# A change to a kernel

A Trainium2 kernel in raw Bass. Each change is traced through the code before it is run; then its result is given, and at the end why.

## The inputs

The reference program's inputs, by name, type and shape:

~~~text
x: float32 [2, 512, 128]
ctx_768: float32 [2, 32, 96]
mask_BxS_bf0: bool [2, 512]
mask_BxS2_bf0: bool [2, 32]
L0_xattn_ln1_w: float32 [128]
L0_xattn_ln1_b: float32 [128]
L0_xattn_qkv_w: float32 [128, 384]
L0_xattn_qkv_b: float32 [384]
L0_xattn_proj_w: float32 [128, 128]
L0_xattn_proj_b: float32 [128]
L0_xattn_ln2_w: float32 [128]
L0_xattn_ln2_b: float32 [128]
L0_xattn_q_w: float32 [128, 128]
L0_xattn_q_b: float32 [128]
L0_xattn_k_w: float32 [96, 128]
L0_xattn_k_b: float32 [128]
L0_xattn_v_w: float32 [96, 128]
L0_xattn_v_b: float32 [128]
L0_xattn_out_w: float32 [128, 128]
L0_xattn_out_b: float32 [128]
L0_xattn_ln3_w: float32 [128]
L0_xattn_ln3_b: float32 [128]
L0_xattn_mlp1_w: float32 [128, 512]
L0_xattn_mlp1_b: float32 [512]
L0_xattn_mlp2_w: float32 [512, 128]
L0_xattn_mlp2_b: float32 [128]
L1_xattn_Wq1: float32 [128, 1024]
L1_xattn_Wk1: float32 [128, 1024]
L1_xattn_Wv1: float32 [128, 1024]
L1_xattn_Wo1: float32 [1024, 128]
L1_xattn_bo1: float32 [128]
L1_xattn_Wq2: float32 [128, 1024]
L1_xattn_Wk2: float32 [96, 1024]
L1_xattn_Wv2: float32 [96, 1024]
L1_xattn_Wo2: float32 [1024, 128]
L1_xattn_bo2: float32 [128]
L1_xattn_Wp: float32 [128, 1024]
L1_xattn_bp: float32 [1024]
L1_xattn_W2: float32 [512, 128]
L1_xattn_b2: float32 [128]
L1_xattn_g1: float32 [128]
L1_xattn_be1: float32 [128]
L1_xattn_g2: float32 [128]
L1_xattn_be2: float32 [128]
L1_xattn_g3: float32 [128]
L1_xattn_be3: float32 [128]
L2_xattn_wq1: float32 [1024, 128]
L2_xattn_wk1: float32 [1024, 128]
L2_xattn_wv1: float32 [1024, 128]
L2_xattn_wo1: float32 [128, 1024]
L2_xattn_bo1: float32 [128]
L2_xattn_wq2: float32 [1024, 128]
L2_xattn_wk2: float32 [1024, 96]
L2_xattn_wv2: float32 [1024, 96]
L2_xattn_wo2: float32 [128, 1024]
L2_xattn_bo2: float32 [128]
L2_xattn_w_geglu: float32 [1024, 128]
L2_xattn_b_geglu: float32 [1024]
L2_xattn_w_ffout: float32 [128, 512]
L2_xattn_b_ffout: float32 [128]
L2_xattn_ln1_g: float32 [128]
L2_xattn_ln1_b: float32 [128]
L2_xattn_ln2_g: float32 [128]
L2_xattn_ln2_b: float32 [128]
L2_xattn_ln3_g: float32 [128]
L2_xattn_ln3_b: float32 [128]
L3_xattn_n1_w: float32 [128]
L3_xattn_n1_b: float32 [128]
L3_xattn_n2_w: float32 [128]
L3_xattn_n2_b: float32 [128]
L3_xattn_n3_w: float32 [128]
L3_xattn_n3_b: float32 [128]
L3_xattn_q1_w: float32 [128, 1024]
L3_xattn_k1_w: float32 [128, 1024]
L3_xattn_v1_w: float32 [128, 1024]
L3_xattn_o1_w: float32 [1024, 128]
L3_xattn_o1_b: float32 [128]
L3_xattn_q2_w: float32 [128, 1024]
L3_xattn_k2_w: float32 [96, 1024]
L3_xattn_v2_w: float32 [96, 1024]
L3_xattn_o2_w: float32 [1024, 128]
L3_xattn_o2_b: float32 [128]
L3_xattn_ff1_w: float32 [128, 1024]
L3_xattn_ff1_b: float32 [1024]
L3_xattn_ff2_w: float32 [512, 128]
L3_xattn_ff2_b: float32 [128]
~~~

## The kernel

This version passes the check below. Parts that the changes do not touch are left out, as marked.

~~~python
import concourse.bass as bass
from concourse import mybir
from contextlib import ExitStack
B, T, C = 2, 512, 128
NT = B * T // 128
TB = T // 128
S, CE = 32, 96
H = 16
D0 = C // H
D = 64
HID = 512
FC = HID // 128
G0 = 4
NG = H // G0
TURNS = H // 2
LOOP_LAYERS = 3
ROW_MASK, ROW_MAX = 3 * D0, 3 * D0 + 1
BIG = 1e30
class Steps:
    def __init__(self, engine, semaphore):
        self.engine, self.semaphore, self.base, self.n = engine, semaphore, 0, 0
    def add(self, instruction):
        instruction.then_inc(self.semaphore, 1)
        self.n += 1
    def wait(self):
        self.engine.wait_ge(self.semaphore, self.base + self.n)
    def enter(self, index, per_turn):
        kept = (self.base, self.n, per_turn)
        self.base, self.n = self.base + self.n + index * per_turn, 0
        return kept
    def leave(self, kept, turns):
        base, n, per_turn = kept
        assert self.n == per_turn, (self.n, per_turn)
        self.base, self.n = base, n + turns * per_turn
def decoder_stack_kernel(nc, x_in, ctx_t, tgt_mask, enc_mask, consts, w0_qk, w0, wk0, vec0, rows0,
                         w_attn, w_ctx, w_cross, w_ff, vec, rows, out):
    f32, f32r, bf16, u8 = mybir.dt.float32, mybir.dt.float32r, mybir.dt.bfloat16, mybir.dt.uint8
    ALU = mybir.AluOpType
    ACT = mybir.ActivationFunctionType
    X = mybir.AxisListType.X
    EPS = 1e-5
    SCALE0 = float(D0) ** -0.5
    SCALE = float(D) ** -0.5
# ... lines 44 to 46 left out
    with ctx:
        def sb(name, shape, dt=f32):
            return ctx.enter_context(nc.sbuf_tensor(name, shape, dt))
        def sem(name):
            return ctx.enter_context(nc.semaphore(name))
# ... lines 52 to 65 left out
        ident_bf = sb("ident_bf", [128, 128], bf16)
        tri_bf = sb("tri_bf", [128, 128], bf16)
# ... lines 68 to 85 left out
        QX = sb("QX", [128, 4, T], f32r)
        KX = sb("KX", [128, 4, T], f32r)
        KB = sb("KB", [128, 4, T], f32r)
        QB = sb("QB", [128, 4, T], f32r)
        V = sb("V", [128, B, TB, C])
# ... lines 91 to 110 left out
        OS = V[:, 0, :, :].rearrange("p t c -> p (t c)")
        QH, KH, QX0 = QX[:, 0, :], QX[:, 1, :], QX[:, 2, :]
        KX0, QM = KX[:, 0:2, :], KX[:, 2:4, :]
# ... lines 114 to 138 left out
        ps = ctx.enter_context(nc.psum_tensor("ps", [128, 8, 512], f32))
        consts_loaded, x_loaded, masks_loaded = sem("consts_loaded"), sem("x_loaded"), sem("masks_loaded")
        w0_loaded, wqk_loaded = sem("w0_loaded"), sem("wqk_loaded")
# ... lines 142 to 151 left out
        q0_ready, q0_hi, q0_done = sem("q0_ready"), sem("q0_hi"), sem("q0_done")
        k0_ready, k0_hi = sem("k0_ready"), sem("k0_hi")
        d0_ready, d0_max = sem("d0_ready"), sem("d0_max")
        m0_ready, m0_done = sem("m0_ready"), sem("m0_done")
        s0_ready, s0_exp, s0_masked = sem("s0_ready"), sem("s0_exp"), sem("s0_masked")
        vg_done, o0_ready, o0_copied = sem("vg_done"), sem("o0_ready"), sem("o0_copied")
        o0_turned, o0_done = sem("o0_turned"), sem("o0_done")
# ... lines 159 to 175 left out
        ATTN, CROSS, FF = range(3)
        UNITS = H * B
        UNITS0 = NG * B
        LAST = TURNS - 1
        def half_nth(L, part, b):
            return (L * 3 + part) * B + b + 1
        def nth(l, i, k, per, e):
            return (l * UNITS + i * 4 + k) * per + e + 1
        def qk_nth(l, i, k, per=1, e=0):
            return nth(l, i, k, per, e) + 2 * per
        def couple_nth(l, i, b):
            return (l * TURNS + i) * B + b + 1
        def pairs_nth(l, i):
            return (l * TURNS + i) * 2 + 2
        def of_pair(i, n):
            if isinstance(i, int):
                return wa[:, i, n * C:(n + 1) * C]
            return wa[:, bass.ds(i, 1), n * C:(n + 1) * C].rearrange("p a n -> p (a n)")
        def score_bank(n):
            return (0, 1, 6, 7)[n % 4]
        def rows_of(b):
            return slice(b * TB, (b + 1) * TB)
        def cols_of(b):
            return slice(b * T, (b + 1) * T)
        @block.sync
        def _(sp):
            sp.dma_start(cst[:, :], consts).then_inc(consts_loaded, 16)
            sp.dma_start(v0[:, :], vec0).then_inc(consts_loaded, 16)
            sp.dma_start(ctxT[:, :], ctx_t).then_inc(w0_loaded, 16)
            sp.dma_start(wkv0[:, :], wk0).then_inc(w0_loaded, 16)
            sp.dma_start(wl0[:, :], w0).then_inc(w0_loaded, 16)
            sp.dma_start(r0[:, :, :], rows0.partition_broadcast(128)).then_inc(w0_loaded, 16)
            sp.dma_start(wqk[:, :], w0_qk[0, :, :]).then_inc(wqk_loaded, 16)
            def layer_loads(l, first):
                layer = bass.ds(l, 1)
# ... lines 211 to 216 left out
                if first:
                    sp.wait_ge(o0_ready, UNITS0)
                else:
                    sp.wait_ge(op_ready, l * TURNS * B)
                sp.dma_start(wa[:, :, :], w_attn[layer, :, :].rearrange("a p (i n) -> (a p) i n", i=TURNS))\
# ... lines 222 to 228 left out
            with sp.Fori(1, NG) as g:
                sp.wait_ge(q0_done, g * B)
                sp.dma_start(wqk[:, :], w0_qk[bass.ds(g, 1), :, :].rearrange("a p n -> (a p) n"))\
                  .then_inc(wqk_loaded, 16)
            layer_loads(0, True)
            with sp.Fori(1, LOOP_LAYERS) as l:
# ... lines 235 to 240 left out
        def _(pool):
# ... lines 242 to 262 left out
            def inverse_std(L, part, halves=range(B)):
                for b in halves:
                    pool.wait_ge(ln_var, half_nth(L, part, b))
                    steps.add(pool.tensor_tensor(veps[:, rows_of(b)], mv[:, rows_of(b), 1], eps[:, rows_of(b)],
                                                 ALU.add))
                    steps.wait()
                    pool.tensor_tensor(rstd[:, rows_of(b)], veps[:, rows_of(b)], mhalf[:, rows_of(b)], ALU.pow)\
                        .then_inc(ln_rstd, 1)
            def add_bias(L, part, row):
                for b in range(B):
                    pool.wait_ge(ln_xhat, half_nth(L, part, b))
                    pool.tensor_tensor(x[:, rows_of(b), :], x[:, rows_of(b), :],
                                       row.unsqueeze(1).to_broadcast([128, TB, C]), ALU.add).then_inc(bias_added, 1)
            def normalise_cross(L):
                for n in range(NT):
                    pool.wait_ge(c_rec, L * NT + n + 1)
                    p = Pc[:, n % 2, :].rearrange("p (h s) -> p h s", s=S)
                    pool.tensor_tensor(p, p, crec[:, n % 2, :].unsqueeze(2).to_broadcast([128, H, S]),
                                       ALU.mult).then_inc(c_norm, 1)
                    if n == NT - 2:
                        inverse_std(L, FF, (0,))
                inverse_std(L, FF, (1,))
            def zero_diagonal(u, b):
                for t in range(TB):
                    pool.wait_ge(s0_exp, (u * TB + t) * 2 + 2)
                    pool.wait_ge(pad_written, u * TB + t + 1)
                    pool.tensor_tensor(pool_pad[:, :], mhalf[:, 0:1], mhalf[:, 0:1], ALU.add)\
                        .then_inc(pad_written, 1)
                    blk = P0[:, b, :, t * T + t * 128:t * T + (t + 1) * 128]
                    pool.affine_select(out=blk, in_=blk, compare_op=ALU.is_ge, fill=0.0, base=0,
                                       pattern=[[0, G0], [1, 128]], channel_multiplier=-1).then_inc(s0_masked, 1)
            inverse_std(0, ATTN)
            pool.wait_ge(w0_loaded, 64)
# ... lines 296 to 327 left out
        def _(act):
            for b in range(B):
                act.dma_start(x[:, rows_of(b), :], x_dram[:, rows_of(b), :]).then_inc(x_loaded, 16)
            def finish_ln(L, part, scale, bias, l=None, halves=range(B)):
                for b in halves:
                    act.wait_ge(ln_turned, half_nth(L, part, b))
                    act.activation(hT[:, cols_of(b)], ps[:, 6 + b, :], ACT.Identity, bias=bias, scale=scale)\
                       .then_inc(ln_hT, 1)
                    if l is not None:
                        act.activation(hTh[:, cols_of(b)], ps[:, 6 + b, :], ACT.Identity, bias=bias, scale=scale)\
                           .then_inc(ln_hi, 1)
            def turn_out(L, n):
                act.wait_ge(ct_ready, L * NT + n + 1)
                if n >= 2:
                    act.wait_ge(co_ready, L * NT + n - 1)
                act.activation(P2T[:, n % 2, :, :].rearrange("p j t -> p (j t)"), ps[:, 2 + n % 2, :],
                               ACT.Copy).then_inc(ct_done, 1)
            def cross_act(L, scale, ff_scale, ff_bias):
                for n in range(NT):
                    act.wait_ge(c_sub, L * NT + n + 1)
                    if n >= 2:
                        act.wait_ge(ct_ready, L * NT + n - 1)
                    act.activation(Pc[:, n % 2, :], Ec[:, n % 2, :], ACT.Exp, scale=scale).then_inc(c_exp, 1)
                    if n >= 1:
                        turn_out(L, n - 1)
                turn_out(L, NT - 1)
                finish_ln(L, FF, ff_scale, ff_bias, halves=(0,))
# ... lines 355 to 367 left out
            def q_hi(u):
                act.wait_ge(q0_ready, u + 1)
                act.activation(QH[:, :], ps[:, 4, :], ACT.Identity, bias=wqk[:, 256:257]).then_inc(q0_hi, 1)
            def k_hi(u):
                act.wait_ge(k0_ready, u + 1)
                act.activation(KH[:, :], ps[:, 5, :], ACT.Identity, bias=wqk[:, 257:258]).then_inc(k0_hi, 1)
            def exps0(u, b, t):
                for j2 in range(2):
                    act.wait_ge(s0_ready, (u * TB + t) * 2 + j2 + 1)
                    act.activation(P0[:, b, 2 * j2:2 * j2 + 2, t * T + t * 128:(t + 1) * T],
                                   ps[:, 2 + 2 * j2:4 + 2 * j2, 0:T - t * 128], ACT.Exp, scale=SCALE0)\
                       .then_inc(s0_exp, 1)
            def sums_out(u):
                act.wait_ge(o0_ready, u + 1)
                act.activation(OS, ps[:, 7, :], ACT.Copy).then_inc(o0_copied, 1)
            def unit0_act(u, b, first=False, more=True):
                for t in range(TB):
                    exps0(u, b, t)
                if not first:
                    sums_out(u - 1)
                if more:
                    q_hi(u + 2)
                    k_hi(u + 2)
            for u in range(2):
                q_hi(u)
                k_hi(u)
            unit0_act(0, 0, first=True)
            unit0_act(1, 1)
            with act.Fori(1, NG - 1) as g:
                for b in range(B):
                    unit0_act(g * B + b, b)
            for b in range(B):
                unit0_act(UNITS0 - B + b, b, more=False)
            sums_out(UNITS0 - 1)
            for b in range(B):
                act.wait_ge(ot0_ready, b + 1)
                act.activation(OT0[:, cols_of(b)], ps[:, b, :], ACT.Copy).then_inc(ot0_done, 1)
            finish_ln(0, CROSS, v0[:, 2:3], v0[:, 3:4])
            cross_act(0, SCALE0, v0[:, 4:5], v0[:, 5:6])
            for b in range(B):
                for j in range(FC):
                    n = b * FC + j
                    if n == 2:
# ... lines 411 to 415 left out
            with act.Fori(0, LOOP_LAYERS) as l:
                def weights_hi(i, n):
                    act.activation(Wh[:, n, :], of_pair(i, n), ACT.Copy).then_inc(w_hi, 1)
# ... lines 419 to 421 left out
                for n, dst in enumerate((K2b, V2b)):
                    act.wait_ge(kv2_ready, 1 + l * 2 + n + 1)
                    for e in range(2):
                        half = slice(64 * e, 64 * e + 64)
                        ins = act.activation(
                            dst[half, :, :, e * S:(e + 1) * S].rearrange("p j b s -> p (j b) s"),
# ... lines 428 to 442 left out
                def halves(e):
                    return slice(64 * e, 64 * e + 64), slice(64 - 64 * e, 128 - 64 * e)
                def q_hi_parts(i, k, slot):
                    act.wait_ge(qk_ready, qk_nth(l, i, k))
                    for e in range(2):
                        own = halves(e)[0]
                        act.activation(QX[own, slot + e, :], ps[own, 6, :], ACT.Copy)
                        act.activation(QB[own, slot + e, :], ps[own, 6, :], ACT.Copy).then_inc(qk_hi, 1)
                def k_hi_parts(i, k, slot):
                    act.wait_ge(qk_ready, qk_nth(l, i, k))
                    for e in range(2):
                        own, other = halves(e)
                        act.activation(KX[own, slot + e, :], ps[own, 6, :], ACT.Copy)
                        act.activation(KX[other, slot + e, :], ps[own, 6, :], ACT.Copy).then_inc(qk_hi, 1)
                def v_out(i, b):
                    act.wait_ge(v_ready, couple_nth(l, i, b))
                    act.activation(V[:, b, :, :].rearrange("p t c -> p (t c)"), ps[:, 6, :], ACT.Copy)\
                       .then_inc(v_done, 1)
                def exps(i, k, e):
                    act.wait_ge(s_ready, nth(l, i, k, 2, e))
                    act.activation(Pt[:, k, 2 * e:2 * e + 2, :], ps[:, 2 * e:2 * e + 2, :], ACT.Exp,
                                   scale=SCALE).then_inc(s_exp, 1)
                def sums_out(i, b):
                    act.wait_ge(o_ready, couple_nth(l, i, b))
                    act.activation(Os, ps[:, 7, :], ACT.Copy).then_inc(o_copied, 1)
                def unit(i, k, first=False):
                    more = not (i is LAST and k >= 2)
                    if k == 3:
# ... lines 471 to 507 left out
        def _(dve):
            steps = Steps(dve, dve_step)
            def ln_stats(L, part, b, x_ready, x_nth):
                dve.wait_ge(x_ready, x_nth)
                for n in range(b * TB, (b + 1) * TB):
                    ins = dve.bn_stats(stats[:, n, :], x[:, n, :])
                steps.add(ins)
                steps.wait()
                dve.memset(dve_pad[:, :], 0.0)
                for n in range(b * TB, (b + 1) * TB):
                    ins = dve.bn_aggr(mv[:, n, :], stats[:, n, :])
                ins.then_inc(ln_var, 1)
            def ln_normalise(L, part, b):
                dve.wait_ge(ln_rstd, half_nth(L, part, b))
                for n in range(b * TB, (b + 1) * TB):
                    ins = dve.tensor_scalar(xhat[:, n, :], x[:, n, :], mv[:, n, 0:1], rstd[:, n:n + 1],
                                            ALU.subtract, ALU.mult)
                ins.then_inc(ln_xhat, 1)
            def layer_norm(L, part, x_ready, x_nth):
                for b in range(B):
                    ln_stats(L, part, b, x_ready, x_nth(b))
                for b in range(B):
                    ln_normalise(L, part, b)
            def cross_dve(L):
                def softmax(n):
                    dve.wait_ge(c_ready, L * NT + n + 1)
                    sc = ps[:, score_bank(n), :].rearrange("p (h s) -> p h s", s=S)
                    steps.add(dve.tensor_reduce(cmax[:, n % 2, :], sc, X, ALU.max))
                    steps.wait()
                    if n >= 2:
                        dve.wait_ge(c_exp, L * NT + n - 1)
                    dve.tensor_tensor(Ec[:, n % 2, :].rearrange("p (h s) -> p h s", s=S), sc,
                                      cmax[:, n % 2, :].unsqueeze(2).to_broadcast([128, H, S]),
                                      ALU.subtract).then_inc(c_sub, 1)
                def sums(n):
                    dve.wait_ge(c_exp, L * NT + n + 1)
                    steps.add(dve.tensor_reduce(csum[:, n % 2, :],
                                                Pc[:, n % 2, :].rearrange("p (h s) -> p h s", s=S), X, ALU.add))
                    steps.wait()
                    if n >= 2:
                        dve.wait_ge(c_norm, L * NT + n - 1)
                    dve.reciprocal(crec[:, n % 2, :], csum[:, n % 2, :]).then_inc(c_rec, 1)
                def add_out(n):
                    dve.wait_ge(bias_added, half_nth(L, CROSS, n // TB))
                    dve.wait_ge(co_ready, L * NT + n + 1)
                    dve.tensor_tensor(x[:, n, :], ps[:, 4 + n % 2, 0:C], x[:, n, :], ALU.add).then_inc(c_added, 1)
# ... lines 554 to 568 left out
            def ff_out(L):
                for b in range(B):
                    dve.wait_ge(bias_added, half_nth(L, FF, b))
                    dve.wait_ge(fo_ready, L * B + b + 1)
                    dve.tensor_tensor(x[:, rows_of(b), :], ps[:, 4 + b, :].rearrange("p (t c) -> p t c", c=C),
                                      x[:, rows_of(b), :], ALU.add).then_inc(ff_added, 1)
                    ln_stats(L + 1, ATTN, b, ff_added, L * B + b + 1)
            dve.wait_ge(consts_loaded, 32)
            dve.tensor_copy(ident_bf[:, :], ident).then_inc(bf_done, 1)
            dve.tensor_copy(tri_bf[:, :], tri).then_inc(bf_done, 1)
            layer_norm(0, ATTN, x_loaded, lambda b: 32)
            dve.wait_ge(zeroed, 5)
            for t in range(TB):
                dve.memset(pick[32 * t:32 * t + 1, t, :], 1.0).then_inc(setup_done, 1)
            dve.wait_ge(masks_loaded, 48)
            dve.tensor_scalar(tmr[:, :, :], tm8[:, :, :], -BIG, None, ALU.mult).then_inc(masks_done, 1)
            steps.add(dve.tensor_scalar(keep[:, :], km8[:, :], -1.0, 1.0, ALU.mult, ALU.add))
            steps.add(dve.tensor_scalar(em[:, :, :], em8[:, :, :], -BIG, None, ALU.mult))
# ... lines 587 to 601 left out
            for b in range(B):
# ... lines 603 to 609 left out
                for t in range(TB):
                    n = b * TB + t
                    dve.tensor_scalar(Vaug[:, n, :, 0:D0], Vaug[:, n, :, 0:D0], keep[:, n:n + 1], None, ALU.mult)
                    ins = dve.tensor_copy(Vaug[:, n, :, D0], keep[:, n:n + 1].to_broadcast([128, H]))
                ins.then_inc(v0_done, 1)
            for b in range(B):
                dve.wait_ge(qb_ready, b + 1)
                steps.add(dve.tensor_tensor(cross_bias[:, b, :].rearrange("p (h s) -> p h s", s=S),
                                            ps[0:1, 6 + b, :].rearrange("p (h s) -> p h s", s=S),
                                            em[:, b, :].unsqueeze(1).to_broadcast([1, H, S]), ALU.add))
                steps.wait()
                dve.tensor_scalar(cross_bias[:, b, :], cross_bias[:, b, :], poison[:, 2 * B + b:2 * B + b + 1], None,
                                  ALU.add).then_inc(cross_bias_done, 1)
            def rests(u, parity):
                dve.wait_ge(q0_hi, u + 1)
                steps.add(dve.tensor_scalar(Qt[:, :], ps[:, 4, :], wqk[:, 256:257], tQ, ALU.add, ALU.mult))
                dve.wait_ge(k0_hi, u + 1)
                steps.add(dve.tensor_scalar(Kt[:, :], ps[:, 5, :], wqk[:, 257:258], tK, ALU.add, ALU.mult))
                steps.wait()
                dve.scalar_tensor_tensor(out=KX0[:, parity, :], in0=KH[:, :].bitcast(f32), scalar=sK, in1=Kt[:, :],
                                         op0=ALU.mult, op1=ALU.add)
            def q_part(u):
                dve.scalar_tensor_tensor(out=QX0[:, :], in0=QH[:, :].bitcast(f32), scalar=sQ, in1=Qt[:, :],
                                         op0=ALU.mult, op1=ALU.add).then_inc(q0_done, 1)
            mcol0_heads = mcol0[:, :, :].rearrange("p t (j r) -> p t j r", r=32)
            def maxima0(u):
                for t in range(TB):
                    for j2 in range(2):
                        dve.wait_ge(d0_ready, (u * TB + t) * 2 + j2 + 1)
                        dve.tensor_reduce(mcol0_heads[:, t, 2 * j2:2 * j2 + 2, ROW_MAX],
                                          ps[:, 2 * j2:2 * j2 + 2, 0:(t + 1) * 128],
                                          X, ALU.max, negate=True).then_inc(d0_max, 1)
            def outputs0(u, heads, cols, b):
                dve.wait_ge(o0_turned, u + 1)
                o = ps[:, 7, :].rearrange("p (t j d) -> p t j d", j=G0, d=32)
                r = rden0[:, b, :].rearrange("p (t j) -> p t j", j=G0)
                steps.add(dve.reciprocal(r, o[:, :, :, D0]))
                steps.wait()
                for t in range(TB):
                    ins = dve.tensor_tensor(O0[:, b * TB + t, cols].rearrange("p (j d) -> p j d", d=D0),
                                            o[:, t, :, 0:D0], r[:, t, :].unsqueeze(2).to_broadcast([128, G0, D0]),
                                            ALU.mult)
                ins.then_inc(o0_done, 1)
            def values_of(u, g, b):
                if isinstance(u, int) and u < 2:
                    pass
                else:
                    dve.wait_ge(o0_ready, u - 1)
                for t in range(TB):
                    ins = dve.tensor_copy(Vg[:, b, t, :, 0:D0 + 1], Vaug[:, b * TB + t, heads_at(g), :])
                ins.then_inc(vg_done, 1)
            def heads_at(g):
                return bass.ds(g * G0, G0)
            def cols_at(g):
                return bass.ds(g * (G0 * D0), G0 * D0)
            def unit0(g, b, last=False, normalise=True):
                u = g * B + b
                if not last:
                    rests(u + 1, (b + 1) % 2)
                dve.wait_ge(m0_ready, u + 1)
                dve.tensor_tensor(QM[:, b, :], ps[:, 6, :], QX0[:, :].bitcast(f32), ALU.add).then_inc(m0_done, 1)
                if not last:
                    dve.wait_ge(m0_done, u + 1)
                    q_part(u + 1)
                if normalise:
                    outputs0(u - 2, heads_at(g - 1), cols_at(g - 1), b)
                values_of(u, g, b)
                if not last:
                    maxima0(u + 1)
            dve.wait_ge(setup_done, 12)
            dve.wait_ge(wqk_loaded, 16)
            rests(0, 0)
            q_part(0)
            maxima0(0)
            unit0(0, 0, normalise=False)
            unit0(0, 1, normalise=False)
            with dve.Fori(1, NG - 1) as g:
                kept = steps.enter(g - 1, 6)
                unit0(g, 0)
                unit0(g, 1)
                steps.leave(kept, NG - 2)
            unit0(NG - 1, 0)
            unit0(NG - 1, 1, last=True)
            for b in range(B):
                outputs0(UNITS0 - B + b, heads_at(NG - 1), cols_at(NG - 1), b)
            for b in range(B):
                dve.wait_ge(bias_added, half_nth(0, ATTN, b))
# ... lines 697 to 702 left out
            with dve.Fori(0, LOOP_LAYERS) as l:
                kept_l = steps.enter(l, 3 * B + 2 * NT)
                def weights_lo(i, n):
                    dve.wait_ge(w_hi, pairs_nth(l, i) - 1 + n)
                    dve.tensor_tensor(Wl[:, n, :], of_pair(i, n), Wh[:, n, :].bitcast(f32),
                                      ALU.subtract).then_inc(w_lo, 1)
# ... lines 709 to 717 left out
                def lo_parts(i, k, slot):
                    dve.wait_ge(qk_hi, qk_nth(l, i, k, 2, 1))
                    for e in range(2):
                        own, other = slice(64 * e, 64 * e + 64), slice(64 - 64 * e, 128 - 64 * e)
                        if k % 2 == 0:
                            ins = dve.tensor_tensor(QX[other, slot + e, :], ps[own, 6, :],
                                                    QX[own, slot + e, :].bitcast(f32), ALU.subtract)
                        else:
                            ins = dve.tensor_tensor(KB[own, slot + e, :], ps[own, 6, :],
                                                    KX[own, slot + e, :].bitcast(f32), ALU.subtract)
                    ins.then_inc(qk_lo, 1)
                def maximum(i, k, t):
                    dve.wait_ge(d_ready, nth(l, i, k, TB, t))
                    dve.tensor_reduce(mcol[:, t:t + 1], ps[:, 4 + t % 2, :], X, ALU.max, negate=True)\
                       .then_inc(d_max, 1)
                def inverse_sums(i, b):
                    dve.wait_ge(l_ready, couple_nth(l, i, b))
                    dve.reciprocal(Lr, ps[:, 5, 0:2 * 128]).then_inc(l_rec, 1)
                def normalise(i, b):
                    dve.wait_ge(o_copied, couple_nth(l, i, b))
                    dve.wait_ge(l_spread, couple_nth(l, i, b))
                    dve.tensor_tensor(On, ps[:, 7, :], Os, ALU.mult).then_inc(o_norm, 1)
                def add_output(i, b):
                    dve.wait_ge(op_ready, couple_nth(l, i, b))
                    dve.tensor_tensor(x[:, rows_of(b), :], ps[:, 7, :].rearrange("p (t c) -> p t c", c=C),
                                      x[:, rows_of(b), :], ALU.add).then_inc(o_done, 1)
                def unit(i, k, first=False, last=False):
                    e = k % 2
                    before = (i, 0) if k >= 2 else None if first else (i - 1, 1)
# ... lines 747 to 801 left out
        def _(pe):
            def turn_ln(L, part, halves=range(B)):
                for b in halves:
                    pe.wait_ge(ln_xhat, half_nth(L, part, b))
                    for t in range(TB):
                        mm = pe.transpose(ps[:, 6 + b, t * 128:(t + 1) * 128], xhat[:, b * TB + t, :], ident)
                    mm.then_inc(ln_turned, 1)
            def cross_pe(L, with_bias):
                def scores(n):
                    b = n // TB
                    if n == 0:
# ... lines 813 to 822 left out
                def turn(n):
                    pe.wait_ge(c_norm, L * NT + n + 1)
                    if n >= 2:
                        pe.wait_ge(ct_done, L * NT + n - 1)
                    for j in range(4):
                        mm = pe.transpose(ps[:, 2 + n % 2, j * 128:(j + 1) * 128], Pc[:, n % 2, j * 128:(j + 1) * 128],
                                          ident)
                    mm.then_inc(ct_ready, 1)
                def outs(n):
                    pe.wait_ge(ct_done, L * NT + n + 1)
                    if n >= 2:
                        pe.wait_ge(c_added, L * NT + n - 1)
                    for j in range(4):
                        mm = pe.matmul(ps[:, 4 + n % 2, 0:C], P2T[:, n % 2, j, :], Um[:, n // TB, j, :],
                                       start=j == 0, stop=j == 3)
                    mm.then_inc(co_ready, 1)
# ... lines 839 to 852 left out
                def outs(b):
                    pe.wait_ge(*used(b * FC + FC - 1))
                    for t in range(TB):
                        for j in range(FC):
                            mm = pe.matmul(ps[:, 4 + b, t * C:(t + 1) * C], uT[:, b, j, t * 128:(t + 1) * 128],
                                           w_out[:, j, :], start=j == 0, stop=j == FC - 1)
                    mm.then_inc(fo_ready, 1)
                def hid(n):
                    b, j = n // FC, n % FC
                    if j == 0:
                        pe.wait_ge(ln_hT, half_nth(L, FF, b))
                    if n >= 2:
                        pe.wait_ge(*used(n - 2))
                    for bank, w in hidden(n, j):
                        mm = pe.matmul(ps[:, bank, :], w, hT[:, cols_of(b)], start=True, stop=True)
                    mm.then_inc(f_ready, 1)
# ... lines 869 to 893 left out
            for b in range(B):
                for j in range(4):
                    mm = pe.matmul(ps[:, 4 + b, j * C:(j + 1) * C], Pc[:, b, j * 128:(j + 1) * 128], w0_out,
                                   start=True, stop=True)
                mm.then_inc(u_ready, 1)
            def q_proj(b):
                pe.matmul(ps[:, 4, :], wqk[:, 0:128], hT[:, cols_of(b)], start=True, stop=True).then_inc(q0_ready, 1)
            def k_proj(b):
                pe.matmul(ps[:, 5, :], wqk[:, 128:256], hT[:, cols_of(b)], start=True, stop=False)
                pe.matmul(ps[:, 5, :], onehot[:, :], tmr[:, b, :], start=False, stop=True).then_inc(k0_ready, 1)
            def row_max_scores(u, b, t, j2, first=False):
                if t == 0 and j2 == 0:
                    pe.wait_ge(q0_done, u + 1)
                elif t == 0:
                    if not first:
                        pe.wait_ge(s0_exp, u * TB * 2 - 1)
                else:
                    pe.wait_ge(d0_max, (u * TB + t) * 2 + j2 - 1)
                w = (t + 1) * 128
                for j in (2 * j2, 2 * j2 + 1):
                    rows_j = slice(32 * j, 32 * j + 32)
                    pe.matmul(ps[:, j, 0:w], QX0[rows_j, t * 128:w], KX0[rows_j, b, 0:w], start=True, stop=False)
                    mm = pe.matmul(ps[:, j, w - 128:w], ident_bf[:, :], tri_bf[:, :], start=False, stop=True)
                mm.then_inc(d0_ready, 1)
            def turn_maxima(u, t):
                if t < TB - 1:
                    pe.wait_ge(d0_max, (u * TB + t) * 2 + 2)
                mm = pe.transpose(ps[:, 6, t * 128:(t + 1) * 128], mcol0[:, t, :], ident)
                if t == TB - 1:
                    mm.then_inc(m0_ready, 1)
            def turned_scores(u, b, t, fresh):
                for j2 in range(2):
                    if not (fresh and t == 0):
                        pe.wait_ge(s0_exp, (u * TB + t) * 2 + j2 - 1)
                    for jj in range(2):
                        rows_j = slice(32 * (2 * j2 + jj), 32 * (2 * j2 + jj) + 32)
                        mm = pe.matmul(ps[:, 2 + 2 * j2 + jj, 0:T - t * 128], KX0[rows_j, b, t * 128:(t + 1) * 128],
                                       QM[rows_j, b, t * 128:T], start=True, stop=True)
                    mm.then_inc(s0_ready, 1)
            def weighted0(b, s):
                for j in range(G0):
                    mm = pe.matmul(ps[32 * j:32 * j + 32, 7, s * 128:T], Vg[:, b, s, j, :],
                                   P0[:, b, j, s * T + s * 128:(s + 1) * T], start=s == 0, stop=s == TB - 1)
                return mm
            def turn_sums(u):
                pe.wait_ge(o0_copied, u + 1)
                for t in range(TB):
                    mm = pe.transpose(ps[:, 7, t * 128:(t + 1) * 128], OS[:, t * 128:(t + 1) * 128], ident)
                mm.then_inc(o0_turned, 1)
            def maxima_and_projections(u, b, project=True, next_group=None, first=False, before=True):
                for n in range(2 * TB):
                    t, j2 = n // 2, n % 2
                    row_max_scores(u, b, t, j2, first)
                    if j2 == 1 and t > 0:
                        turn_maxima(u, t - 1)
                    if before and n == 1:
                        weighted0(b, 2)
                    if before and n == 3:
                        weighted0(b, 3).then_inc(o0_ready, 1)
                    if before and n == 7:
                        turn_sums(u - 2)
                    if project and n == 5:
                        if next_group is not None:
                            pe.wait_ge(wqk_loaded, next_group * 16 + 16)
                        if not first:
                            pe.wait_ge(s0_exp, u * TB * 2)
                        q_proj((b + 1) % 2)
                    if project and n == 6:
                        k_proj((b + 1) % 2)
            def unit0(u, b, first=False, last=False, project=True, next_group=None):
                pe.wait_ge(d0_max, (u + 1) * TB * 2)
                turn_maxima(u, TB - 1)
                pe.wait_ge(m0_done, u + 1)
                turned_scores(u, b, 0, first)
                for t in range(1, TB):
                    turned_scores(u, b, t, False)
                    if not first and t == 1:
                        pe.wait_ge(s0_masked, u * TB)
                        pe.wait_ge(vg_done, u)
                        if not (isinstance(u, int) and u < 2):
                            pe.wait_ge(o0_done, u - 1)
                        weighted0((b + 1) % 2, 0)
                    if not first and t == 3:
                        weighted0((b + 1) % 2, 1)
                if not last:
                    maxima_and_projections(u + 1, (b + 1) % 2, project, next_group, before=not first)
                else:
                    weighted0((b + 1) % 2, 2)
                    weighted0((b + 1) % 2, 3).then_inc(o0_ready, 1)
            pe.wait_ge(bf_done, 2)
            pe.wait_ge(masks_done, 1)
            pe.wait_ge(setup_done, 12)
            pe.wait_ge(cross_bias_done, B)
            pe.wait_ge(g_done, B)
            pe.wait_ge(v0_done, B)
            pe.wait_ge(u_done, B)
            pe.wait_ge(wqk_loaded, 16)
            q_proj(0)
            k_proj(0)
            maxima_and_projections(0, 0, first=True, before=False)
            unit0(0, 0, first=True, next_group=1)
            unit0(1, 1)
            with pe.Fori(1, NG - 1) as g:
                unit0(g * B, 0, next_group=g + 1)
                unit0(g * B + 1, 1)
            unit0(UNITS0 - 2, 0, project=False)
            unit0(UNITS0 - 1, 1, last=True)
            turn_sums(UNITS0 - 2)
            pe.wait_ge(s0_masked, UNITS0 * TB)
            pe.wait_ge(vg_done, UNITS0)
            pe.wait_ge(o0_done, UNITS0 - 1)
            for s in range(TB):
                mm = weighted0(1, s)
            mm.then_inc(o0_ready, 1)
            turn_sums(UNITS0 - 1)
            for b in range(B):
                pe.wait_ge(o0_done, UNITS0 - B + b + 1)
                for t in range(TB):
                    mm = pe.transpose(ps[:, b, t * 128:(t + 1) * 128], O0[:, b * TB + t, :], ident)
# ... lines 1013 to 1023 left out
            with pe.Fori(0, LOOP_LAYERS) as l:
# ... lines 1025 to 1038 left out
                for b in range(B):
# ... lines 1040 to 1042 left out
                    mm.then_inc(u_ready, 1)
                def project(i, k):
                    n, cols = k % 2, cols_of((k // 2 + 1) % 2)
                    if k // 2 != 0:
                        pe.wait_ge(w_lo, pairs_nth(l, 0 if k < 0 else i + 1) - 1 + n)
                    pe.matmul(ps[:, 6, :], Wh[:, n, :], hTh[:, cols], start=True, stop=False)
                    pe.matmul(ps[:, 6, :], Wl[:, n, :], hTh[:, cols], start=False, stop=False)
                    pe.matmul(ps[:, 6, :], Wh[:, n, :], hTl[:, cols], start=False, stop=True).then_inc(qk_ready, 1)
                def values(i, b):
                    for t in range(TB):
                        n = b * TB + t
                        mm = pe.matmul(ps[:, 6, t * C:(t + 1) * C], hT[:, n * 128:(n + 1) * 128], of_pair(i, 2),
                                       start=True, stop=True)
                    mm.then_inc(v_ready, 1)
                def row_max_scores(i, k, t, fresh=False):
                    if not fresh:
                        pe.wait_ge(d_max, nth(l, i, k, TB, t) - 2)
                    pe.matmul(ps[:, 4 + t % 2, :], QX[:, k % 4, t * 128:(t + 1) * 128], KX[:, k % 4, :],
                              start=True, stop=True).then_inc(d_ready, 1)
                def turned_scores(i, k, e, fresh):
                    if not fresh:
                        pe.wait_ge(s_exp, nth(l, i, k, 2, e) - 2)
                    for s in range(2 * e, 2 * e + 2):
                        keys = slice(s * 128, (s + 1) * 128)
                        pe.matmul(ps[:, s, :], KX[:, k, keys], QX[:, k, :], start=True, stop=False)
                        mm = pe.matmul(ps[:, s, :], KB[:, k, keys], QB[:, k, :], start=False, stop=True)
                    mm.then_inc(s_ready, 1)
                def weighted(b, s):
                    for e in range(2):
                        mm = pe.matmul(ps[64 * e:64 * e + 64, 7, :], V[:, b, s, 64 * e:64 * e + 64],
                                       Pt[:, 2 * b + e, s, :], start=s == 0, stop=s == TB - 1)
                    if s == TB - 1:
                        mm.then_inc(o_ready, 1)
                def denominators(i, b):
                    pe.wait_ge(p_sum, nth(l, i, 2 * b + 1, 1, 0))
                    for e in range(2):
                        for t in range(TB):
                            mm = pe.matmul(ps[32 * t:32 * t + 32, 5, e * 128:(e + 1) * 128], ones[:, :],
                                           Psum[:, 2 * b + e, t * 128:(t + 1) * 128], start=True, stop=True)
                    mm.then_inc(l_ready, 1)
                def spread_inverse(i, b):
                    pe.wait_ge(l_rec, couple_nth(l, i, b))
                    pe.wait_ge(o_copied, couple_nth(l, i, b))
                    for t in range(TB):
                        for e in range(2):
                            mm = pe.matmul(ps[64 * e:64 * e + 64, 7, t * 128:(t + 1) * 128], pick[:, t, :],
                                           Lr[:, e * 128:(e + 1) * 128], start=True, stop=True)
                    mm.then_inc(l_spread, 1)
                def out_rows(i, b):
                    pe.wait_ge(o_norm, couple_nth(l, i, b))
                    for t in range(TB):
                        mm = pe.matmul(ps[:, 7, t * C:(t + 1) * C], On[:, t * 128:(t + 1) * 128], of_pair(i, 3),
                                       start=True, stop=True)
                    mm.then_inc(op_ready, 1)
                def unit(i, k, first=False, last=False):
                    b, e = k // 2, k % 2
                    before = (i, 0) if b == 1 else None if first else (i - 1, 1)
# ... lines 1100 to 1120 left out
                    if e == 0 and before:
                        pe.wait_ge(d_max, nth(l, i, k + 1, TB, 1))
                        denominators(*before)
                        if not (first and b == 1):
                            pe.wait_ge(o_done, couple_nth(l, *before) - 1)
                        weighted(before[1], 0)
                        weighted(before[1], 1)
                    turned_scores(i, k, 1, none_before)
                    if not last:
                        row_max_scores(i, k + 1, 2)
                        if e == 0 and before:
                            pe.wait_ge(l_rec, couple_nth(l, *before))
                        row_max_scores(i, k + 1, 3)
                    if e == 0:
# ... lines 1135 to 1178 left out
def kernel(**inputs):
# ... lines 1180 to 1189 left out
    row = _np.arange(128) % 32
# ... lines 1191 to 1207 left out
    def chunks(w):
        return w.reshape(-1, 128, w.shape[1]).transpose(1, 0, 2).reshape(128, -1)
# ... lines 1210 to 1216 left out
    def three(first, second, third, turned=True):
        second = a[n2 + second]
        return a[n1 + first], second.T if turned else second, a[n3 + third]
    def stack(*parts):
        return _np.stack([_np.concatenate(layer, axis=-1) for layer in zip(*parts)])
    def by_head(ws):
        return [w.T.reshape(H, D, C) for w in ws]
    def out_by_head(ws):
        return [w.reshape(H, D, C) for w in ws]
    def pair_cols(ws):
        return [w.reshape(C, H // 2, 2 * D).transpose(1, 0, 2) for w in ws]
    def pair_rows(ws):
        return [w.reshape(H // 2, 2 * D, C) for w in ws]
    def by_pair(ws):
        return [w.reshape(H // 2, 128, C).transpose(1, 0, 2) for w in ws]
# ... lines 1232 to 1238 left out
    def col(ws):
        return [w.reshape(-1, 128).T for w in ws]
# ... lines 1241 to 1253 left out
    for name, v in arrays.items():
        args.append(nc.dram_tensor(name, v.shape, _mybir.dt.from_np(v.dtype), kind="ExternalInput").ap())
    out = nc.dram_tensor("out", (B, T, C), _mybir.dt.float32, kind="ExternalOutput").ap()
# ... lines 1257 to 1260 left out
~~~

## The check

Each version is built for the chip and then run in the instruction-level simulator with its race detector on. The run must end, and the outputs must be finite and agree with the reference within bounds. A version can fail by a data race, a semaphore race, a deadlock, NaN or inf, wrong values, a read of memory that it has not written, or a refusal by the build. The simulator fills memory that was never written with NaN and refuses most reads of bytes that still belong to an earlier tile.

## Change 1, to the kernel above

~~~diff
--- before.py
+++ after.py
@@ -193,6 +193,8 @@
             return wa[:, bass.ds(i, 1), n * C:(n + 1) * C].rearrange("p a n -> p (a n)")
         def score_bank(n):
             return (0, 1, 6, 7)[n % 4]
+        MAX_STEPS = [(0, 0, 4), (1, 0, 2), (1, 2, 4)] + [(t, j, j + 1) for t in (2, 3) for j in range(G0)]
+        NMAX = len(MAX_STEPS)
         def rows_of(b):
             return slice(b * TB, (b + 1) * TB)
         def cols_of(b):
@@ -381,10 +383,10 @@
                 act.wait_ge(o0_ready, u + 1)
                 act.activation(OS, ps[:, 7, :], ACT.Copy).then_inc(o0_copied, 1)
             def unit0_act(u, b, first=False, more=True):
+                if not first:
+                    sums_out(u - 2)
                 for t in range(TB):
                     exps0(u, b, t)
-                if not first:
-                    sums_out(u - 1)
                 if more:
                     q_hi(u + 2)
                     k_hi(u + 2)
@@ -392,13 +394,14 @@
                 q_hi(u)
                 k_hi(u)
             unit0_act(0, 0, first=True)
-            unit0_act(1, 1)
+            unit0_act(1, 1, first=True)
             with act.Fori(1, NG - 1) as g:
                 for b in range(B):
                     unit0_act(g * B + b, b)
             for b in range(B):
                 unit0_act(UNITS0 - B + b, b, more=False)
-            sums_out(UNITS0 - 1)
+            for u in range(UNITS0 - 2, UNITS0):
+                sums_out(u)
             for b in range(B):
                 act.wait_ge(ot0_ready, b + 1)
                 act.activation(OT0[:, cols_of(b)], ps[:, b, :], ACT.Copy).then_inc(ot0_done, 1)
@@ -632,13 +635,13 @@
                 dve.scalar_tensor_tensor(out=QX0[:, :], in0=QH[:, :].bitcast(f32), scalar=sQ, in1=Qt[:, :],
                                          op0=ALU.mult, op1=ALU.add).then_inc(q0_done, 1)
             mcol0_heads = mcol0[:, :, :].rearrange("p t (j r) -> p t j r", r=32)
-            def maxima0(u):
-                for t in range(TB):
-                    for j2 in range(2):
-                        dve.wait_ge(d0_ready, (u * TB + t) * 2 + j2 + 1)
-                        dve.tensor_reduce(mcol0_heads[:, t, 2 * j2:2 * j2 + 2, ROW_MAX],
-                                          ps[:, 2 * j2:2 * j2 + 2, 0:(t + 1) * 128],
-                                          X, ALU.max, negate=True).then_inc(d0_max, 1)
+            def maxima0(u, steps_n):
+                for n in steps_n:
+                    t, j, end = MAX_STEPS[n]
+                    dve.wait_ge(d0_ready, u * NMAX + n + 1)
+                    scores = ps[:, n % 2, 0:(end - j) * (t + 1) * 128].rearrange("p (j k) -> p j k", j=end - j)
+                    dve.tensor_reduce(mcol0_heads[:, t, j:end, ROW_MAX], scores, X, ALU.max, negate=True)\
+                       .then_inc(d0_max, 1)
             def outputs0(u, heads, cols, b):
                 dve.wait_ge(o0_turned, u + 1)
                 o = ps[:, 7, :].rearrange("p (t j d) -> p t j d", j=G0, d=32)
@@ -671,16 +674,20 @@
                 if not last:
                     dve.wait_ge(m0_done, u + 1)
                     q_part(u + 1)
+                if not last:
+                    maxima0(u + 1, range(0, 3))
+                values_of(u, g, b)
+                if not last:
+                    maxima0(u + 1, range(3, 7))
                 if normalise:
                     outputs0(u - 2, heads_at(g - 1), cols_at(g - 1), b)
-                values_of(u, g, b)
                 if not last:
-                    maxima0(u + 1)
+                    maxima0(u + 1, range(7, NMAX))
             dve.wait_ge(setup_done, 12)
             dve.wait_ge(wqk_loaded, 16)
             rests(0, 0)
             q_part(0)
-            maxima0(0)
+            maxima0(0, range(NMAX))
             unit0(0, 0, normalise=False)
             unit0(0, 1, normalise=False)
             with dve.Fori(1, NG - 1) as g:
@@ -901,35 +908,33 @@
             def k_proj(b):
                 pe.matmul(ps[:, 5, :], wqk[:, 128:256], hT[:, cols_of(b)], start=True, stop=False)
                 pe.matmul(ps[:, 5, :], onehot[:, :], tmr[:, b, :], start=False, stop=True).then_inc(k0_ready, 1)
-            def row_max_scores(u, b, t, j2, first=False):
-                if t == 0 and j2 == 0:
+            def row_max_scores(u, b, n):
+                t, j, end = MAX_STEPS[n]
+                if n == 0:
                     pe.wait_ge(q0_done, u + 1)
-                elif t == 0:
-                    if not first:
-                        pe.wait_ge(s0_exp, u * TB * 2 - 1)
-                else:
-                    pe.wait_ge(d0_max, (u * TB + t) * 2 + j2 - 1)
+                if n >= 2:
+                    pe.wait_ge(d0_max, u * NMAX + n - 1)
                 w = (t + 1) * 128
-                for j in (2 * j2, 2 * j2 + 1):
-                    rows_j = slice(32 * j, 32 * j + 32)
-                    pe.matmul(ps[:, j, 0:w], QX0[rows_j, t * 128:w], KX0[rows_j, b, 0:w], start=True, stop=False)
-                    mm = pe.matmul(ps[:, j, w - 128:w], ident_bf[:, :], tri_bf[:, :], start=False, stop=True)
-                mm.then_inc(d0_ready, 1)
+                for h in range(j, end):
+                    rows_h = slice(32 * h, 32 * h + 32)
+                    pe.matmul(ps[:, n % 2, (h - j) * w:(h - j + 1) * w], QX0[rows_h, t * 128:w],
+                              KX0[rows_h, b, 0:w], start=True, stop=False)
+                diagonal = ps[:, n % 2, 0:(end - j) * w].rearrange("p (j k) -> p j k", j=end - j)[:, :, w - 128:w]
+                pe.matmul(diagonal, ident_bf[:, :], tri_bf[:, :].unsqueeze(1).to_broadcast([128, end - j, 128]),
+                          start=False, stop=True).then_inc(d0_ready, 1)
             def turn_maxima(u, t):
-                if t < TB - 1:
-                    pe.wait_ge(d0_max, (u * TB + t) * 2 + 2)
+                pe.wait_ge(d0_max, u * NMAX + (1, 3, 7, NMAX)[t])
                 mm = pe.transpose(ps[:, 6, t * 128:(t + 1) * 128], mcol0[:, t, :], ident)
                 if t == TB - 1:
                     mm.then_inc(m0_ready, 1)
-            def turned_scores(u, b, t, fresh):
-                for j2 in range(2):
-                    if not (fresh and t == 0):
-                        pe.wait_ge(s0_exp, (u * TB + t) * 2 + j2 - 1)
-                    for jj in range(2):
-                        rows_j = slice(32 * (2 * j2 + jj), 32 * (2 * j2 + jj) + 32)
-                        mm = pe.matmul(ps[:, 2 + 2 * j2 + jj, 0:T - t * 128], KX0[rows_j, b, t * 128:(t + 1) * 128],
-                                       QM[rows_j, b, t * 128:T], start=True, stop=True)
-                    mm.then_inc(s0_ready, 1)
+            def turned_scores(u, b, t, j2, fresh):
+                if not (fresh and t == 0):
+                    pe.wait_ge(s0_exp, (u * TB + t) * 2 + j2 - 1)
+                for j in (2 * j2, 2 * j2 + 1):
+                    rows_j = slice(32 * j, 32 * j + 32)
+                    mm = pe.matmul(ps[:, 2 + j, 0:T - t * 128], KX0[rows_j, b, t * 128:(t + 1) * 128],
+                                   QM[rows_j, b, t * 128:T], start=True, stop=True)
+                mm.then_inc(s0_ready, 1)
             def weighted0(b, s):
                 for j in range(G0):
                     mm = pe.matmul(ps[32 * j:32 * j + 32, 7, s * 128:T], Vg[:, b, s, j, :],
@@ -940,46 +945,58 @@
                 for t in range(TB):
                     mm = pe.transpose(ps[:, 7, t * 128:(t + 1) * 128], OS[:, t * 128:(t + 1) * 128], ident)
                 mm.then_inc(o0_turned, 1)
-            def maxima_and_projections(u, b, project=True, next_group=None, first=False, before=True):
-                for n in range(2 * TB):
-                    t, j2 = n // 2, n % 2
-                    row_max_scores(u, b, t, j2, first)
-                    if j2 == 1 and t > 0:
-                        turn_maxima(u, t - 1)
-                    if before and n == 1:
-                        weighted0(b, 2)
-                    if before and n == 3:
-                        weighted0(b, 3).then_inc(o0_ready, 1)
-                    if before and n == 7:
-                        turn_sums(u - 2)
-                    if project and n == 5:
-                        if next_group is not None:
-                            pe.wait_ge(wqk_loaded, next_group * 16 + 16)
-                        if not first:
-                            pe.wait_ge(s0_exp, u * TB * 2)
-                        q_proj((b + 1) % 2)
-                    if project and n == 6:
-                        k_proj((b + 1) % 2)
-            def unit0(u, b, first=False, last=False, project=True, next_group=None):
-                pe.wait_ge(d0_max, (u + 1) * TB * 2)
-                turn_maxima(u, TB - 1)
+            def unit0(u, b, first=False, last=False, project=True, next_group=None, turns=True):
+                other = (b + 1) % 2
+                def row_max(n):
+                    if not last:
+                        row_max_scores(u + 1, other, n)
                 pe.wait_ge(m0_done, u + 1)
-                turned_scores(u, b, 0, first)
-                for t in range(1, TB):
-                    turned_scores(u, b, t, False)
-                    if not first and t == 1:
-                        pe.wait_ge(s0_masked, u * TB)
-                        pe.wait_ge(vg_done, u)
-                        if not (isinstance(u, int) and u < 2):
-                            pe.wait_ge(o0_done, u - 1)
-                        weighted0((b + 1) % 2, 0)
-                    if not first and t == 3:
-                        weighted0((b + 1) % 2, 1)
+                turned_scores(u, b, 0, 0, first)
+                turned_scores(u, b, 0, 1, first)
+                row_max(0)
+                row_max(1)
+                turned_scores(u, b, 1, 0, first)
+                row_max(2)
+                turned_scores(u, b, 1, 1, first)
+                row_max(3)
+                if turns:
+                    turn_sums(u - 2)
+                turned_scores(u, b, 2, 0, first)
+                row_max(4)
+                turned_scores(u, b, 2, 1, first)
+                row_max(5)
+                turned_scores(u, b, 3, 0, first)
+                row_max(6)
+                turned_scores(u, b, 3, 1, first)
+                row_max(7)
                 if not last:
-                    maxima_and_projections(u + 1, (b + 1) % 2, project, next_group, before=not first)
-                else:
-                    weighted0((b + 1) % 2, 2)
-                    weighted0((b + 1) % 2, 3).then_inc(o0_ready, 1)
+                    turn_maxima(u + 1, 0)
+                    turn_maxima(u + 1, 1)
+                row_max(8)
+                if not first:
+                    pe.wait_ge(s0_masked, u * TB)
+                    pe.wait_ge(vg_done, u)
+                    if turns:
+                        pe.wait_ge(o0_done, u - 1)
+                    weighted0(other, 0)
+                if project:
+                    if next_group is not None:
+                        pe.wait_ge(wqk_loaded, next_group * 16 + 16)
+                    pe.wait_ge(s0_exp, (u + 1) * TB * 2)
+                    q_proj(b)
+                row_max(9)
+                if project:
+                    k_proj(b)
+                row_max(10)
+                if not last:
+                    turn_maxima(u + 1, 2)
+                if not first:
+                    weighted0(other, 1)
+                if not last:
+                    turn_maxima(u + 1, TB - 1)
+                if not first:
+                    weighted0(other, 2)
+                    weighted0(other, 3).then_inc(o0_ready, 1)
             pe.wait_ge(bf_done, 2)
             pe.wait_ge(masks_done, 1)
             pe.wait_ge(setup_done, 12)
@@ -990,14 +1007,19 @@
             pe.wait_ge(wqk_loaded, 16)
             q_proj(0)
             k_proj(0)
-            maxima_and_projections(0, 0, first=True, before=False)
-            unit0(0, 0, first=True, next_group=1)
-            unit0(1, 1)
+            for n in range(NMAX):
+                row_max_scores(0, 0, n)
+            for t in range(TB):
+                turn_maxima(0, t)
+            q_proj(1)
+            k_proj(1)
+            unit0(0, 0, first=True, next_group=1, turns=False)
+            unit0(1, 1, turns=False)
             with pe.Fori(1, NG - 1) as g:
                 unit0(g * B, 0, next_group=g + 1)
                 unit0(g * B + 1, 1)
             unit0(UNITS0 - 2, 0, project=False)
-            unit0(UNITS0 - 1, 1, last=True)
+            unit0(UNITS0 - 1, 1, last=True, project=False)
             turn_sums(UNITS0 - 2)
             pe.wait_ge(s0_masked, UNITS0 * TB)
             pe.wait_ge(vg_done, UNITS0)
~~~

### Trace

1. The hunks, in order.
   - `MAX_STEPS` and `NMAX` = 11 are new: (t, first head, end head).
   - ACT: `sums_out(u - 2)` now precedes the exps. Unit 1 is `first=True`, and two `sums_out` calls form the tail. These touch OS, bank 7, `o0_ready` and `o0_copied`.
   - DVE: `maxima0` takes step ranges and reads banks 0 and 1 only (`n % 2`). `unit0` interleaves it with `values_of` and `outputs0`.
   - PE: `row_max_scores` packs up to four heads in one bank and adds one broadcast `diagonal` matmul. `turn_maxima` uses counts 1, 3, 7, 11, and `turned_scores` is split by `j2`.
   - PE: `unit0` is rewritten as one interleaving, with its prologue and tail.

2. Sizes. Step 0 is 4×128 = 512 fp32, steps 1 and 2 are 2×256 = 512, steps 3 to 6 are 384, and steps 7 to 10 are 512. Each fits one 2 KiB bank. `diagonal` is [128, k, 128], and its moving operand is [128, k, 128] with step 0 over heads, at most 512 columns. No printed rule forbids a repeated source. Sizes close.

3. Can a step overwrite a bank before DVE has read it? Step n≥2 waits `d0_max >= u * NMAX + n - 1`, which means steps 0..n-2 are read, and step n-2 used the same bank. Across units, step 10 of unit u is in bank 0, and step 0 of u+1 uses bank 0 too. Step 0 waits `q0_done` u+2. DVE reaches `q_part(u + 1)` only after `m0_ready` u+1, whose transpose waited for 11 maxima. Ordered.

4. Counts of `turn_maxima`: t=0 is finished by 1 step, t=1 by 3, t=2 by 7 and t=3 by 11. In DVE order, `m0_ready` u+1 comes before any mcol0 write for u+1, so mcol0 is not overwritten under a transpose. Bank 6 is rewritten for u+1 after PE waited `m0_done` u+1, hence after the QM read.

5. Do the projections collide with scores in banks 4 and 5? In unit u, `q_proj(b)` projects u+2 after `s0_exp >= (u+1)*8`, so all exps of u are over. `row_max(0)` already waited `q0_done` u+2, so `rests(u+1)` has read the old projection. In unit u+1 the turned scores wait `m0_done` u+2. DVE signals that only after `rests(u+2)`, which itself waits `q0_hi` and `k0_hi`. At the start, `q_proj(1)` follows a `row_max_scores` that waited `q0_done` 1. The same chain guards QH and KH. KX0 parity u+1 is rewritten after `q0_hi` u+2, thus after unit u-1's exps, its last matmul users.

6. Bank 7 and OS. PE unit u raises `o0_ready` to u at its end. For u=2, ACT `sums_out(0)` needs 1, raised in unit 1; `turn_sums(0)` needs `o0_copied` 1; DVE `outputs0(0)` follows; then `weighted0` waits `o0_done` 1. For u=7, `turn_sums(5)` and `o0_done` 6 match in the same way. In the tail, `sums_out(6)` needs `o0_ready` 7, raised at unit 7's end; the last weighted sum waits `o0_done` 7, which `outputs0(6)` gives; then `sums_out(7)` needs 8. The counts meet.

7. Is there a deadlock in the interleaving? DVE does maxima 0–2, then `values_of` (needs `o0_ready` u-1, from the previous PE unit), then 3–6, then `outputs0(u-2)` (needs `turn_sums`, issued after step 3), then 7–10. PE's step 8 needs 7 maxima, which precede `outputs0`; the `o0_done` wait needs `outputs0`; step 9 needs 8. No cycle. For u=0, `wqk_loaded` 32 needs `q0_done` 2, which comes early in DVE unit 0. `steps` still adds 6 per loop turn.

8. Does the accumulation in the packed bank hold? The lines are `pe.matmul(ps[:, n % 2, (h - j) * w:(h - j + 1) * w], QX0[rows_h, t * 128:w], ... start=True, stop=False)` for each h, then `diagonal` with `start=False`. The Trainium skill's PSUM page says a first-in-group matmul clears the written-bits of its whole 2 KiB bank on the quadrants it writes, and that a later non-first matmul overwrites where a bit is clear.
   - Step 0: head 0 sets columns 0:128; head 1 clears the bank and sets 128:256; head 2 does likewise; head 3 leaves only 384:512 set.
   - The `diagonal` matmul therefore adds for head 3 and overwrites for heads 0, 1 and 2.
   - Steps 1 and 2: the later head's start clears the earlier one's bits, so heads 0 and 2 lose their diagonal block at t=1.
   - Steps 3 to 10 hold one head each and add properly.

   The removed code gave every head its own bank, so it had no such clearing.

9. What do the lost scores do? In those blocks DVE sees `tri` alone. Its values are in left-out lines; as a causal mask it would be 0 for allowed keys. For t=0, heads 0–2, the stored maximum would then be about 0 whatever the scores are. For t=1, heads 0 and 2, the diagonal keys do not count. The maximum enters QM and shifts the exponent. A shift cancels in softmax while logits are small. With a true maximum far above it, `Exp` overflows to inf, the sum is inf, and inf times its zero reciprocal is NaN. With one far below it, the sum is 0 and its reciprocal inf. Logit sizes are not printed. The hi/lo split of q and k (`rests`, `q_part`) and the masked maximum itself point to large logits.

10. Second concern in the same lines: `rows_h` puts heads on different 32-row tiles, and they now write one bank back to back. The Trainium skill's PSUM page says writes from different row tiles into one bank × quadrant collide and that software must keep them apart. Nothing printed separates heads 0 to 3 of step 0. Matmul order on the queue is program order, and whether the race detector judges two TensorE writes this way is not shown.

11. Weighing. The cross-engine waits close. Step 8's clearing is certain on every schedule and met in the first step of unit 0. On a chip it reaches an output as inf or NaN if logits are large, and cancels if they are small. The row-tile conflict is the rival outcome. The likeliest forecast is overflow in the exponentials of early rows.

Verdict before the run: it produces NaN or inf (chance of passing: 20 in 100).

### Result

The version failed with a data race.

~~~text
PsumBankConflict: PSUM bank conflict (core 0): PE WRITE(ps) and the earlier PE WRITE(ps) both use PSUM bank 0, partitions 0-31, and nothing orders them: the earlier instruction is PE instruction #34 and engine PE is only synchronized with PE instructions through #33. PSUM collision: two Tensor Engine matmuls from different row tiles (stationary operands at SBUF partitions 0 and 32, tiling mode 32x128) write the same PSUM bank quadrant (partitions 0-127 and 0-127) without ordering. The PE array runs different row tiles of one tiling mode concurrently; on trn2 this is NRT error 1004 (PSUM_COLLISION) at 4 or more fp32 columns per matmul and silently wrong sums at 1-2 columns.
Prior Instruction I-2929 :  PE Matmult wait:S[q0_done]>=1 out=[dt.float32@ps_set:[[4096, 128], [1, 128]]] in=[dt.float32r@KX_set:[[2048, 32], [1, 128]], dt.float32r@QX_set+1024:[[2048, 32], [1, 128]]] start_tensor_calc=True stop_tensor_calc=False tile_size=(32, 128) tile_position=(0, 0) 
Current Instruction I-2930 :  PE Matmult out=[dt.float32@ps_set+128:[[4096, 128], [1, 128]]] in=[dt.float32r@KX_set+65536:[[2048, 32], [1, 128]], dt.float32r@QX_set+66560:[[2048, 32], [1, 128]]] start_tensor_calc=True stop_tensor_calc=False tile_size=(32, 128) tile_position=(32, 0) 
~~~

## Trying a fix

Step 10 found it: I-2929 (#34, tile (0, 0)) and I-2930 (tile (32, 0)) are heads 0 and 1 of step 0 in bank 0, synchronized only through #33. Packed heads need completion waits, plus one `start` per bank against step 8's clearing.

~~~diff
--- before.py
+++ after.py
@@ -153,4 +153,5 @@
         k0_ready, k0_hi = sem("k0_ready"), sem("k0_hi")
         d0_ready, d0_max = sem("d0_ready"), sem("d0_max")
+        d0_head = sem("d0_head")
         m0_ready, m0_done = sem("m0_ready"), sem("m0_done")
         s0_ready, s0_exp, s0_masked = sem("s0_ready"), sem("s0_exp"), sem("s0_masked")
@@ -196,4 +197,5 @@
         MAX_STEPS = [(0, 0, 4), (1, 0, 2), (1, 2, 4)] + [(t, j, j + 1) for t in (2, 3) for j in range(G0)]
         NMAX = len(MAX_STEPS)
+        HEAD_WAITS = sum(hi - lo - 1 for _, lo, hi in MAX_STEPS)
         def rows_of(b):
             return slice(b * TB, (b + 1) * TB)
@@ -916,8 +918,13 @@
                     pe.wait_ge(d0_max, u * NMAX + n - 1)
                 w = (t + 1) * 128
+                waited = sum(hi - lo - 1 for _, lo, hi in MAX_STEPS[:n])
                 for h in range(j, end):
                     rows_h = slice(32 * h, 32 * h + 32)
-                    pe.matmul(ps[:, n % 2, (h - j) * w:(h - j + 1) * w], QX0[rows_h, t * 128:w],
-                              KX0[rows_h, b, 0:w], start=True, stop=False)
+                    if h > j:
+                        pe.wait_ge(d0_head, u * HEAD_WAITS + waited + h - j)
+                    mm = pe.matmul(ps[:, n % 2, (h - j) * w:(h - j + 1) * w], QX0[rows_h, t * 128:w],
+                                   KX0[rows_h, b, 0:w], start=h == j, stop=False)
+                    if h < end - 1:
+                        mm.then_inc(d0_head, 1)
                 diagonal = ps[:, n % 2, 0:(end - j) * w].rearrange("p (j k) -> p j k", j=end - j)[:, :, w - 128:w]
                 pe.matmul(diagonal, ident_bf[:, :], tri_bf[:, :].unsqueeze(1).to_broadcast([128, end - j, 128]),
~~~

Each packed head now waits for the preceding head's completion. The targets are 1, 2, 3 in step 0, 4 in step 1 and 5 in step 2, five per unit, matching the increments. Only the first head clears the bank, so later heads overwrite clear columns and `diagonal` adds everywhere. The remaining risks are one more semaphore, the simulator's handling of the broadcast `diagonal`, and a race elsewhere in the new interleaving. The traced waits make passing likely. Chance of passing: 82 in 100.

The patched version passed the check.

The run confirms that the patched version passes; it was not run on a chip. The patch cures the fault and keeps `MAX_STEPS`, the packing and the interleaving. It gives up the overlap between the row tiles of a packed step. No run had the waits without `start=h == j`, so the run does not prove that the new `start` was needed. The printed code shows no other place to mend.

## Why change 1 failed

The rule that decides is in the message and on the Trainium skill's PSUM page: different row tiles of one tiling mode may not write one bank × quadrant at the same time, and software must separate them. Disjoint columns do not help.

Before the change each head had its own bank, `ps[:, j, 0:w]`, and a bank took new row-maximum scores only after its last reader had finished.

A chip would be harmed: both sources give error 1004 at 4 or more fp32 columns, and these matmuls write 128.

The trace in hindsight. Step 10 found the cause, then set it aside because "whether the race detector judges two TensorE writes this way is not shown". Yet the check runs with its race detector on, and the rule was already cited.

Step 11 misranked it. The conflict is met at the second matmul of step 0, whatever the values are. The forecast of inf or NaN needed what step 9 admits is unprinted: "Logit sizes are not printed", and the values of `tri` too. It also comes much later, at the exponentials.

Step 8's clearing of written-bits follows from the PSUM page, but no run shows its effect: the failing run stopped before it, and the patched version removes it together with the conflict. The counts in steps 2 to 7 recount correctly and stand unchanged in the patched version.

To carry over. When a change packs several TensorE outputs into one PSUM bank and 32-partition quadrant, check whether their operands lie on different row tiles of one tiling mode: disjoint columns and queue order do not separate such writes, while a wait on the earlier matmul's completion does. Check as well that a later group's `start=True` does not clear bits that another group in the same bank and quadrant still needs.
